# A change to a kernel

A Trainium2 kernel in raw Bass. Each change is traced through the code before it is run; then its result is given, and at the end why.

## The inputs

The reference program's inputs, by name, type and shape:

~~~text
x: float32 [8, 128, 256]
ctx_2048: float32 [8, 128, 256]
mask_BxS2_bf1: bool [8, 128]
L0_xattn_Wq: float32 [256, 256]
L0_xattn_bq: float32 [256]
L0_xattn_Wkv: float32 [256, 512]
L0_xattn_bkv: float32 [512]
L0_xattn_Wp: float32 [256, 256]
L0_xattn_bp: float32 [256]
L0_ffn_gate_w: float32 [8, 256]
L0_ffn_gate_proj_w: float32 [8, 176, 256]
L0_ffn_up_proj_w: float32 [8, 176, 256]
L0_ffn_down_proj_w: float32 [8, 256, 176]
L0_ffn_shared_gate_proj_w: float32 [704, 256]
L0_ffn_shared_up_proj_w: float32 [704, 256]
L0_ffn_shared_down_proj_w: float32 [256, 704]
L0_ffn_shared_expert_gate_w: float32 [1, 256]
L1_ffn_gate_weight: float32 [32, 256]
L1_ffn_gate_up_proj: float32 [32, 192, 256]
L1_ffn_down_proj: float32 [32, 256, 96]
L1_ffn_similarity: float32 [32, 32]
L2_xattn_ln_w: float32 [256]
L2_xattn_ln_b: float32 [256]
L2_xattn_wq: float32 [2048, 256]
L2_xattn_wq_scale: float32 []
L2_xattn_q_in_scale: float32 [256]
L2_xattn_wqx: float32 [2048, 256]
L2_xattn_wqx_scale: float32 []
L2_xattn_qx_in_scale: float32 [256]
L2_xattn_wk: float32 [1024, 256]
L2_xattn_wk_scale: float32 []
L2_xattn_k_in_scale: float32 [256]
L2_xattn_wv: float32 [1024, 256]
L2_xattn_wv_scale: float32 []
L2_xattn_v_in_scale: float32 [256]
L2_xattn_w_kv_x: float32 [2048, 256]
L2_xattn_qln_w: float32 [128]
L2_xattn_qln_b: float32 [128]
L2_xattn_kln_w: float32 [128]
L2_xattn_kln_b: float32 [128]
L2_xattn_qxln_w: float32 [128]
L2_xattn_qxln_b: float32 [128]
L2_xattn_kxln_w: float32 [128]
L2_xattn_kxln_b: float32 [128]
L2_xattn_wproj: float32 [256, 4096]
L2_xattn_proj_w_scale: float32 []
L2_xattn_proj_in_scale: float32 []
L2_xattn_proj_smooth: float32 [4096]
L2_ffn_Wg: float32 [8, 256, 256]
L2_ffn_Wu: float32 [8, 256, 256]
L2_ffn_Wd: float32 [8, 256, 256]
L2_ffn_Wr: float32 [256, 8]
L2_ffn_temperature: float32 [1]
L3_xattn_Wq: float32 [256, 256]
L3_xattn_Wk: float32 [256, 64]
L3_xattn_Wv: float32 [256, 64]
L3_xattn_Wo: float32 [256, 256]
L3_ffn_router_weight: float32 [64, 256]
L3_ffn_gate_up_proj: float32 [64, 256, 192]
L3_ffn_down_proj: float32 [64, 96, 256]
~~~

## The kernel

This version passes the check below. Parts that the changes do not touch are left out, as marked.

~~~python
from contextlib import ExitStack
import numpy as np
import concourse.bass as bass
from concourse import mybir
F32 = mybir.dt.float32
BF16 = mybir.dt.bfloat16
I16 = mybir.dt.int16
I32 = mybir.dt.int32
U8 = mybir.dt.uint8
U32 = mybir.dt.uint32
ALU = mybir.AluOpType
ACT = mybir.ActivationFunctionType
AX = mybir.AxisListType.X
P = 128
D = 256
KD = D // P
# ... lines 17 to 19 left out
HALF = 512
class Program:
# ... lines 22 to 27 left out
    def credit(self, eng, sem, n):
        cell = self.credits[:, self.n_credits:self.n_credits + 1]
        self.n_credits += 1
        if eng is self.nc.scalar:
            eng.activation(cell, self.ident[:, 0:1], ACT.Copy).then_inc(sem, n)
        else:
            eng.memset(cell, 0.0).then_inc(sem, n)
    def sb(self, name, shape, dt=F32):
        return self.ctx.enter_context(self.nc.sbuf_tensor(name, shape, dt))
# ... lines 37 to 41 left out
    v, piece, heads = pg.nc.vector, 1024, 8
    ch = Chain(None, pg.sem("l2_mean_steps"))
    def beside(dve, c):
        ch.eng = dve
        def mean(dst, rows):
            ch.link(v.tensor_reduce(dst, rows, AX, ALU.add))
            return v.tensor_scalar(dst, dst, heads / piece, None, ALU.mult)
        if c < 6 or 12 <= c < 16:
            half, (i, k) = (0, divmod(c, KD)) if c < 6 else (1, divmod(c - 10, KD))
            if half == 0:
                dve.wait_ge(pg.l2_w_in, 16 * 3)
            else:
                dve.wait_ge(pg.l2_rest_in, 16)
            rows = pg.l2_raw[:, k, i * piece:(i + 1) * piece].rearrange("p (h d) -> p h d", h=heads)
            mean(pg.l2_means[:, half, k, i * heads:(i + 1) * heads], rows).then_inc(pg.l2_mean_in, 1)
        elif c in (16, 18):
            k = (c - 16) // 2
            rows = pg.l2_wx[:, k, 0:piece].rearrange("p (h d) -> p h d", h=heads)
            dst = pg.l2_means[:, 1, k, 0:heads]
            ch.link(mean(dst, rows))
            ch.link(v.tensor_tensor(rows, rows, dst.unsqueeze(2).to_broadcast([P, heads, piece // heads]), ALU.subtract))
    return beside
def l2_split(pg, pool):
    g, piece, heads = pg.nc.gpsimd, 1024, 8
    ch, rest_in, centred = Chain(pool, pg.sem("l2_split_steps")), pg.l2_rest_in, 0
    pool.wait_ge(pg.l2_w_in, 16 * 3)
    for half, sets in enumerate((((K_, 0, 1), (Q_, 1024, 2)), ((V_, 0, 1), (QX, 1024, 2)))):
        if half:
            pool.dma_start(pg.l2_raw[:], pg.dram["l2_w"][:, :, 3072:6144]).then_inc(rest_in, 16)
            pool.wait_ge(rest_in, 16)
        for which, base, n in sets:
            for i in range(n):
                for k in range(KD):
                    at, c = base + i * piece, which * KD + k
                    raw = pg.l2_raw[:, k, at:at + piece]
                    if which == V_:
                        ch.link(g.tensor_scalar(raw, raw, pg.l2_in_scale[:, c:c + 1], None, ALU.mult))
                    else:
                        centred += 1
                        pool.wait_ge(pg.l2_mean_in, centred)
                        for h in range(heads):
                            at_h, m = at + h * P, at // P + h
                            ch.add(g.tensor_scalar(pg.l2_raw[:, k, at_h:at_h + P], pg.l2_raw[:, k, at_h:at_h + P], pg.l2_means[:, half, k, m:m + 1],
                                                   pg.l2_in_scale[:, c:c + 1], ALU.subtract, ALU.mult))
                        ch.wait()
                    for part in range(3):
                        out = pg.l2_w3[:, part, k, 3072 * half + at:3072 * half + at + piece]
                        ch.link(g.tensor_copy(out, raw))
                        if part < 2:
                            ch.link(g.tensor_tensor(raw, raw, out, ALU.subtract))
def clear_semaphores(pg):
    pg.nc.clear_and_free_semaphores(pg.sems)
    pg.sems = []
    pg.nc.all_engine_barrier()
def setup(pg):
    nc = pg.nc
    pg.x = pg.sb("x_res", [P, B, D])
    pg.xn = pg.sb("x_norm", [P, B, D])
    pg.xnT = pg.sb("x_normT", [P, KD, T])
    pg.ident = pg.sb("ident", [P, P])
    pg.identb = pg.sb("identb", [P, P], BF16)
    pg.credits, pg.n_credits = pg.sb("credits", [P, 64]), 0
    pg.zero_row = pg.sb("zero_row", [P, D])
    pg.ctxt = pg.sb("ctx_tok", [P, B, D])
    pg.ctxT = pg.sb("ctxT", [P, KD, T])
    pg.x_in, pg.ctx_in, pg.id_set = (pg.sem(n) for n in ("x_in", "ctx_in", "id_set"))
    id0 = pg.sem("id_zero")
    with ExitStack() as st:
        block = st.enter_context(nc.Block())
        @block.sync
        def _(sp):
            for half in (slice(0, B // 2), slice(B // 2, B)):
                sp.dma_start(pg.x[:, half, :], pg.dram["x"][half].rearrange("b p d -> p b d")).then_inc(pg.x_in, 16)
            sp.dma_start(pg.ctxt[:], pg.dram["ctx"].rearrange("b p d -> p b d")).then_inc(pg.ctx_in, 16)
        @block.gpsimd
        def _(pool):
            nc.gpsimd.memset(pg.ident[:], 0.0).then_inc(id0, 1)
            nc.gpsimd.memset(pg.identb[:], 0.0).then_inc(id0, 1)
            pool.wait_ge(id0, 2)
            for m in (pg.ident, pg.identb):
# ... lines 122 to 127 stand in the diff
        pg.sem(f"{name}_{n}") for n in ("stats", "meanvar", "vareps", "sd", "rstd", "negmean", "xn_act", "xn_dve", "turned", "kept"))
    PAIRS, GROUP = B // 2, B // 2
    with ExitStack() as st:
        stats = st.enter_context(nc.sbuf_tensor(f"{name}_st", [P, B, 6], F32))
        mv = st.enter_context(nc.sbuf_tensor(f"{name}_mv", [P, B, 2], F32))
        rs = st.enter_context(nc.sbuf_tensor(f"{name}_rs", [P, 3, B], F32))
        nb = st.enter_context(nc.sbuf_tensor(f"{name}_nb", [P, GROUP], F32))
        ps = [[st.enter_context(nc.psum_tensor(f"{name}_ps{i}{k}", [P, 2 * P], F32)) for k in range(KD)] for i in range(PAIRS)]
        block = st.enter_context(nc.Block())
        low, high = slice(0, GROUP), slice(GROUP, B)
        if preload is not None:
            @block.sync
            def _(sp):
                preload(sp)
        @block.vector
        def _(dve):
            v = nc.vector
            def spread(tiles):
                for t in tiles:
                    v.bn_stats(stats[:, t, :], src[:, t, :]).then_inc(stats_in, 1)
            def moments(group, tiles):
                for t in tiles:
                    dve.wait_ge(stats_in, t + 1)
                    v.bn_aggr(mv[:, t, :], stats[:, t, :]).then_inc(mean_in, 1)
                dve.wait_ge(mean_in, tiles[-1] + 1)
                if twice:
                    v.tensor_scalar(rs[:, 0, group], mv[:, group, 1], 1.0 + LN_EPS, LN_EPS ** 2, ALU.mult, ALU.add).then_inc(var_in, 1)
                else:
                    v.tensor_scalar(rs[:, 0, group], mv[:, group, 1], LN_EPS, None, ALU.add).then_inc(var_in, 1)
            if name == "l0xn":
                dve.wait_ge(pg.x_in, 16 * 2)
            spread(range(0, 4))
            moments(low, range(0, 4))
            spread(range(4, 6))
            dve.wait_ge(sd_in, 1)
            v.reciprocal(rs[:, 2, low], rs[:, 1, low]).then_inc(rs_in, 1)
            dve.wait_ge(rs_in, 1)
            v.scalar_tensor_tensor(out=nb[:], in0=mv[:, low, 0], scalar=-1.0, in1=rs[:, 2, low], op0=ALU.mult, op1=ALU.mult).then_inc(nb_in, 1)
            spread(range(6, 8))
            moments(high, range(4, 8))
            dve.wait_ge(sd_in, 2)
            v.reciprocal(rs[:, 2, high], rs[:, 1, high]).then_inc(rs_in, 1)
            dve.wait_ge(rs_in, 2)
            for t in range(GROUP, B):
                v.tensor_scalar(pg.xn[:, t, :], src[:, t, :], mv[:, t, 0:1], rs[:, 2, t:t + 1], ALU.subtract, ALU.mult).then_inc(xn_dve, 1)
            for i in range(PAIRS):
                dve.wait_ge(turned, 2 * i + 2)
                v.tensor_copy(pg.xnT[:, 1, 2 * i * P:2 * (i + 1) * P], ps[i][1][:]).then_inc(kept, 1)
        @block.scalar
        def _(act):
            s = nc.scalar
            def centre(t):
                s.activation(pg.xn[:, t, :], src[:, t, :], ACT.Identity, scale=rs[:, 2, t:t + 1], bias=nb[:, t:t + 1]).then_inc(xn_act, 1)
            act.wait_ge(var_in, 1)
            s.activation(rs[:, 1, low], rs[:, 0, low], ACT.Sqrt).then_inc(sd_in, 1)
            act.wait_ge(nb_in, 1)
            for t in range(3):
                centre(t)
            act.wait_ge(var_in, 2)
            s.activation(rs[:, 1, high], rs[:, 0, high], ACT.Sqrt).then_inc(sd_in, 1)
            centre(3)
            for i in range(PAIRS):
                act.wait_ge(turned, 2 * i + 1)
# ... lines 191 to 196 stand in the diff
                        t = 2 * i + j
                        if k == 0:
                            if t < GROUP:
                                pe.wait_ge(xn_act, t + 1)
                            else:
# ... lines 202 to 207 stand in the diff
    def __init__(self, eng, sem):
        self.eng, self.sem, self.n, self.base = eng, sem, 0, 0
    def add(self, ins):
        self.n += 1
        ins.then_inc(self.sem, 1)
    def wait(self):
        self.eng.wait_ge(self.sem, self.base + self.n)
    def link(self, ins):
        self.add(ins)
        self.wait()
def ffn_block(pg, name, E, rows, scratch, weights, n_chunks, ahead, tiles, segments, pool_last, allocate, pool_prog, act_prog, vector_prog, pe_prog,
              sp_prog=None, beside=None):
    nc = pg.nc
    moving = isinstance(tiles, int)
    SW, SH = ahead + 2, ahead + 1
    w, w_in = pg.expert_w, pg.expert_w_in
    class R:
        pass
    r = R()
    r.name, r.E, r.pg = name, E, pg
    r.w, r.w_in = pg.router_w, pg.router_w_in
    r.logits, r.steps, r.route, r.turned, r.kept, r.stored, r.consts, r.act_done, r.vec_done, r.pe_done, r.const_steps, r.const_in = (
        pg.sem(f"{name}r_{s}") for s in ("logits", "steps", "route", "turned", "kept", "stored", "consts",
                                         "act_done", "vec_done", "pe_done", "const_steps", "const_in"))
    route_in = [pg.sem(f"{name}e_route_in{j}") for j in range(2)]
    gu_done, silu_done, copied, early_done, mul_done, routed, downs, y_done, added = (
        pg.sem(f"{name}e_{n}") for n in ("gu_done", "silu_done", "copied", "early_done", "mul_done", "routed", "downs", "y_done", "added"))
    with ExitStack() as st:
        def sb(m, shape, dt=F32):
            return st.enter_context(nc.sbuf_tensor(f"{name}r_{m}", shape, dt))
        n_logits = r.w.shape[2]
        r.io = sb("iota", [P, E])
        r.ex = sb("ex", [P, B, E])
        r.cw = sb("cw", [P, B, rows])
        r.best = sb("best", [P, B, 8])
        r.at = sb("at", [P, B, 8], U32)
        r.atf = sb("atf", [P, B, 8])
        r.small = sb("small", [P, 4, B])
        h = st.enter_context(nc.sbuf_tensor(f"{name}e_h", [P, SH, T], F32))
        r.cwT = h[0:rows, ahead, :]
        sil = st.enter_context(nc.sbuf_tensor(f"{name}e_sil", [P, 2, HALF], F32))
        upc = st.enter_context(nc.sbuf_tensor(f"{name}e_up", [P, 2, HALF], F32))
        if name == "l1":
            route = pg.ctxt[:].rearrange("p (a b) d -> p a (b d)", a=2)
        else:
            route = st.enter_context(nc.sbuf_tensor(f"{name}e_route", [P, 2, T], F32))[:]
        y = st.enter_context(nc.psum_tensor(f"{name}e_y", [P, B, D], F32))
        gu = [st.enter_context(nc.psum_tensor(f"{name}e_gu{i}", [P, 2, HALF], F32)) for i in range(2)]
        def bank(i):
            return y[:, 2 * i:2 * i + 2, :].rearrange("p a d -> p (a d)")
        r.lg = bank(0).rearrange("p (b e) -> p b e", e=64)
        r.tp = r.ot = [bank(1), bank(2)]
        r.rows = [bank(3), bank(0)]
        allocate(r, sb)
        block = st.enter_context(nc.Block())
        early = 2 * ahead
        def cols(n):
            return slice((n % 2) * HALF, (n % 2 + 1) * HALF)
        def route_of(c):
            if moving:
                turn = c // 3
                return turn % 2, turn // 2
            at = 0
            for j, count in enumerate(segments):
                at += count
                if c < at:
                    return j, 0
        @block.sync
        def _(sp):
            def spread(at, n):
                return scratch[at:at + n, :].unsqueeze(1).to_broadcast([n, P // n, T])
            def turn_in(turn):
                if turn >= 2:
                    sp.wait_ge(routed, 2 * 3 * (turn - 1))
                sp.dma_start(route[:, turn % 2, :], spread(turn * tiles, tiles)).then_inc(route_in[turn % 2], 16)
            if sp_prog:
                sp_prog(r, sp)
            sp.wait_ge(r.kept, 2)
            sp.dma_start(scratch, r.cwT).then_inc(r.stored, 16)
            sp.wait_ge(r.stored, 16)
            if moving:
                turn_in(0)
                turn_in(1)
            else:
                for j, (at, n) in enumerate(tiles):
                    sp.dma_start(route[:, j, :], spread(at, n)).then_inc(route_in[j], 16)
            for c in range(SW, n_chunks):
                if moving and (c - SW + 1) % 3 == 0:
                    turn_in((c - SW + 1) // 3 + 1)
                sp.wait_ge(downs, c - SW + 1)
                sp.dma_start(w[:, c % SW, :], weights[c]).then_inc(w_in[c % SW], 16)
        @block.gpsimd
        def _(pool):
            pool_prog(r, pool)
            for n in range(early):
                pool.wait_ge(copied, n + 1)
                pool.wait_ge(silu_done, n + 1)
                nc.gpsimd.tensor_tensor(h[:, n // 2, cols(n)], sil[:, n % 2, :], upc[:, n % 2, :], ALU.mult).then_inc(early_done, 1)
            if pool_last:
                pool_last(pg, pool)
        @block.tensor
        def _(pe):
            def up(n):
                c, half = divmod(n, 2)
                pe.wait_ge(w_in[c % SW], 16 * (c // SW) + 16)
                if n >= 2 and n - 2 < early:
                    pe.wait_ge(copied, n - 1)
                    pe.wait_ge(silu_done, n - 1)
                elif n >= 2:
                    pe.wait_ge(mul_done, n - 2 - early + 1)
                for m in range(2):
                    for k in range(KD):
                        last = nc.tensor.matmul(gu[half][:, m, :], w[:, c % SW, (2 * k + m) * P:(2 * k + m + 1) * P],
                                                pg.xnT[:, k, cols(n)], start=(k == 0), stop=(k == KD - 1))
                last.then_inc(gu_done, 1)
            def down(c):
                pe.wait_ge(routed, 2 * c + 2)
                for t in range(B):
                    last = nc.tensor.matmul(y[:, t, :], h[:, c % SH, t * P:(t + 1) * P], w[:, c % SW, WG:CHUNK],
                                            start=(c == 0 and t % 2 == 0), stop=False, skip_group_check=True)
                    if c == n_chunks - 1 and t % 2:
                        last.then_inc(y_done, 1)
                if c < n_chunks - 1:
                    last.then_inc(downs, 1)
            filled = [0]
            def fill(n):
                for _ in range(n):
                    up(filled[0])
                    filled[0] += 1
            r.fill_pe = fill
            pe.wait_ge(r.w_in, 16)
            for t in range(B):
                for k in range(KD):
                    last = nc.tensor.matmul(r.lg[:, t, 0:n_logits], pg.xnT[:, k, t * P:(t + 1) * P], r.w[:, k, :],
                                            start=(k == 0), stop=(k == KD - 1))
            last.then_inc(r.logits, 1)
            pe_prog(r, pe)
            pe.wait_ge(r.route, 1)
            for g in range(2):
                for i in range(4):
                    last = nc.tensor.transpose(r.tp[g][0:rows, i * P:(i + 1) * P], r.cw[:, 4 * g + i, :], pg.ident[:])
                last.then_inc(r.turned, 1)
            fill(early - filled[0])
            pe.wait_ge(r.kept, 2)
            for c in range(n_chunks):
                if c + ahead < n_chunks:
# ... lines 354 to 359 stand in the diff
            filled = [0]
            def silu(n):
                act.wait_ge(gu_done, n + 1)
                if 2 <= n < early + 2:
                    act.wait_ge(early_done, n - 1)
                if n < early:
                    s.activation(upc[:, n % 2, :], gu[n % 2][:, 1, :], ACT.Copy).then_inc(copied, 1)
                s.activation(sil[:, n % 2, :], gu[n % 2][:, 0, :], ACT.Silu).then_inc(silu_done, 1)
            def fill(n):
                for _ in range(n):
                    silu(filled[0])
                    filled[0] += 1
            r.fill_act = fill
            act_prog(r, act)
            for g in range(2):
                act.wait_ge(r.turned, g + 1)
                s.activation(r.cwT[:, g * HALF:(g + 1) * HALF], r.tp[g][0:rows, :], ACT.Copy).then_inc(r.kept, 1)
            for n in range(filled[0], 2 * n_chunks):
                silu(n)
        @block.vector
        def _(dve):
            v = nc.vector
            vector_prog(r, dve, Chain(dve, r.steps))
            def multiply(n):
                c = n // 2
                dve.wait_ge(silu_done, n + 1)
                if n % 2 == 0 and c >= SH:
                    dve.wait_ge(downs, c - SH + 1)
                v.tensor_tensor(h[:, c % SH, cols(n)], sil[:, n % 2, :], gu[n % 2][:, 1, :], ALU.mult).then_inc(mul_done, 1)
            def weigh(c):
                buf, use = route_of(c)
                dve.wait_ge(route_in[buf], 16 * use + 16)
                for n in (2 * c, 2 * c + 1):
                    if n < early:
                        dve.wait_ge(early_done, n + 1)
                    else:
                        dve.wait_ge(mul_done, n - early + 1)
                    v.tensor_tensor(h[:, c % SH, cols(n)], h[:, c % SH, cols(n)], route[:, buf, cols(n)], ALU.mult).then_inc(routed, 1)
            for c in range(n_chunks):
                weigh(c)
                if c + ahead < n_chunks:
                    multiply(2 * (c + ahead))
                    multiply(2 * (c + ahead) + 1)
                if beside:
                    beside(dve, c)
            for b in range(4):
                dve.wait_ge(y_done, b + 1)
                v.tensor_tensor(pg.x[:, 2 * b:2 * b + 2, :], pg.x[:, 2 * b:2 * b + 2, :], y[:, 2 * b:2 * b + 2, :], ALU.add).then_inc(added, 1)
            dve.wait_ge(added, 4)
def soft_vector(r, dve, ch):
    v, E = r.pg.nc.vector, r.E
    wide = [P, B, E]
    ch.link(v.tensor_reduce(r.small[:, 0, :], r.lg[:, :, 0:E], AX, ALU.max))
    v.tensor_tensor(r.ex[:], r.lg[:, :, 0:E], r.small[:, 0, :].unsqueeze(2).to_broadcast(wide), ALU.subtract).then_inc(r.vec_done, 1)
    dve.wait_ge(r.act_done, 2)
    ch.link(v.tensor_reduce(r.small[:, 1, :], r.ex[:], AX, ALU.add))
    ch.link(v.reciprocal(r.small[:, 2, :], r.small[:, 1, :]))
    ch.link(v.tensor_tensor(r.ex[:], r.ex[:], r.small[:, 2, :].unsqueeze(2).to_broadcast(wide), ALU.mult))
def best_vector(r, ch, src):
    v = r.pg.nc.vector
    for t in range(B):
        ch.add(v.max(r.best[:, t, :], src[:, t, :]))
    ch.wait()
    for t in range(B):
        ch.add(v.max_index(r.at[:, t, :], r.best[:, t, :], src[:, t, :]))
    ch.wait()
    ch.link(v.tensor_copy(r.atf[:], r.at[:]))
def two_best(r, dve, ch, src, one):
    v = r.pg.nc.vector
    wide = [P, B, r.E]
    best_vector(r, ch, src)
    dve.wait_ge(r.consts, 1)
    for j in range(2):
        ch.add(v.tensor_tensor(one[:, j], r.io[:].unsqueeze(1).to_broadcast(wide), r.atf[:, :, j:j + 1].to_broadcast(wide), ALU.is_equal))
    ch.wait()
    ch.link(v.tensor_tensor(one[:, 0], one[:, 0], one[:, 1], ALU.add))
def iota_pool(r, pool):
    r.pg.nc.gpsimd.iota(r.io[:], [[1, r.E]], 0, 0, allow_small_or_imprecise_dtypes=True).then_inc(r.consts, 1)
def exp_scalar(r, act):
    act.wait_ge(r.vec_done, 1)
# ... lines 440 to 458 left out
def router_l1(pg, scratch, *args):
# ... lines 460 to 481 left out
    def pe_prog(r, pe):
        r.fill_pe(2)
        pe.wait_ge(r.vec_done, 2)
        for g in range(2):
            for i in range(4):
                last = nc.tensor.transpose(r.ot[g][:, i * P:(i + 1) * P],
                                           r.one[:, 4 * g + i, S:K, :].rearrange("p k e -> p (k e)"), pg.ident[:])
# ... lines 489 to 614 left out
def attention_l1(pg):
# ... lines 616 to 621 left out
    with ExitStack() as st:
        def sb(m, shape, dt=F32):
            return st.enter_context(nc.sbuf_tensor(f"l1x_{m}", shape, dt))
        def psum(m, shape, dt=F32):
            return st.enter_context(nc.psum_tensor(f"l1x_{m}", shape, dt))
# ... lines 627 to 637 left out
        on = sb("on", [P, 2, D])
# ... lines 639 to 689 left out
        def _(pe):
            def score(q, pr):
                b, par = divmod(q, 2)
                ps = freed(pe, "s", q, pr)
# ... lines 694 to 696 left out
                for mh in range(2):
                    for jj in range(2):
                        rows = slice(32 * (2 * pr + jj), 32 * (2 * pr + jj) + 32)
                        last = nc.tensor.matmul(ps[:, jj, mh * D:(mh + 1) * D], qm[rows, par, b, mh * P:(mh + 1) * P], cb[rows, par, b, :],
                                                start=True, stop=True)
                last.then_inc(scores, 1)
            def turn_max(q):
# ... lines 704 to 706 left out
                for mh in range(2):
                    last = nc.tensor.transpose(nmT[:, mh * P:(mh + 1) * P], nm[:, q % 2, mh, :], pg.ident[:])
                last.then_inc(nm_turned, 1)
            def shift(q, pr):
                b, par = divmod(q, 2)
                ps = freed(pe, "t", q, pr)
                if pr == 0:
                    pe.wait_ge(augmented, q + 1)
                for nh in range(2):
                    for jj in range(2):
                        rows = slice(32 * (2 * pr + jj), 32 * (2 * pr + jj) + 32)
                        last = nc.tensor.matmul(ps[:, jj, nh * D:(nh + 1) * D], cb[rows, par, b, nh * P:(nh + 1) * P], qa[rows, par, :],
# ... lines 719 to 748 left out
        def _(act):
# ... lines 750 to 754 left out
            for q in range(Q):
                for pr in range(2):
# ... lines 757 to 759 left out
                    ps = ring[slot_of["t", q, pr] % 3]
                    nc.scalar.activation(pT[:, q % 2, 2 * pr:2 * pr + 2].rearrange("p j k n -> p (j k n)"),
                                         ps[:].rearrange("p j n -> p (j n)"), ACT.Exp).then_inc(exped, 1)
        @block.vector
        def _(dve):
# ... lines 765 to 771 left out
            def top(q, pr):
                par = q % 2
                z = C * (1 - par)
                ps = ring[slot_of["s", q, pr] % 3]
                out = nm[:, par].rearrange("p m (j r) -> p j m r", r=32)[:, 2 * pr:2 * pr + 2, :, z]
                dve.wait_ge(scores, 2 * q + pr + 1)
                v.tensor_reduce(out, ps[:].rearrange("p j (m n) -> p j m n", m=2), AX, ALU.max, negate=True).then_inc(maxed, 1)
# ... lines 779 to 806 left out
def attention_l3(pg, pre):
# ... lines 808 to 814 left out
    with ExitStack() as st:
        def sb(m, shape, dt=F32):
            return st.enter_context(nc.sbuf_tensor(f"l3x_{m}", shape, dt))
        def psum(m, shape, dt=F32):
            return st.enter_context(nc.psum_tensor(f"l3x_{m}", shape, dt))
# ... lines 820 to 837 left out
        on = sb("on", [P, 2, D])
# ... lines 839 to 874 left out
        def _(pe):
# ... lines 876 to 890 left out
            def score(b, pr):
                ps = freed(pe, "s", b, pr)
                if b == 0 and pr == 0:
                    pe.wait_ge(s["proj_kept"], kept_after[-1])
                for j in range(J):
                    for jj in range(2):
                        g = 2 * pr + jj
                        last = nc.tensor.matmul(ps[:, jj, tile(j)], qT[rows(g), j, tile(b)], kT[rows(g), tile(b)], start=True, stop=True)
                last.then_inc(s["scores"], 1)
            def turn_max(b):
# ... lines 901 to 903 left out
                for j in range(J):
                    last = nc.tensor.transpose(nmT[:, tile(j)], nm[:, b % 2, j, :], pg.ident[:])
                last.then_inc(s["nm_turned"], 1)
            def shift(b, pr):
                ps = freed(pe, "t", b, pr)
                pe.wait_ge(s["augmented"], b + 1)
                for jj in range(2):
                    g = 2 * pr + jj
                    last = nc.tensor.matmul(ps[:, jj, :], kT[rows(g), tile(b)], qa[rows(g), b % 2].rearrange("p j q -> p (j q)"), start=True, stop=True)
# ... lines 913 to 920 left out
            def turn_back(b):
# ... lines 922 to 924 left out
                for j in range(J):
                    last = nc.tensor.transpose(bk[:, tile(j)], oS[:, b % 2, tile(j)], pg.ident[:])
                last.then_inc(s["o_back"], 1)
            def turn_output(b):
# ... lines 929 to 931 left out
                for k in range(KD):
                    last = nc.tensor.transpose(f[:, tile(k)], on[:, b % 2, tile(k)], pg.ident[:])
# ... lines 934 to 987 left out
        def _(dve):
            vec, ch = nc.vector, Chain(dve, s["steps"])
            ch.link(vec.tensor_reduce(sel[:], pg.ident[:].rearrange("p (g r) -> p r g", r=32), AX, ALU.add))
# ... lines 991 to 999 left out
            def keep(n):
                what, half, j = jobs[n]
                dve.wait_ge(s["proj"], n + 1)
                if what == "q":
                    ps = banks[n % 8].rearrange("p (b q) -> p b q", q=P)
                    vec.scalar_tensor_tensor(out=qT[:, j, half * HALF:(half + 1) * HALF].rearrange("p (b q) -> p b q", q=P), in0=ps, scalar=0.25,
# ... lines 1006 to 1061 left out
def attention_l2(pg, pre):
# ... lines 1063 to 1067 left out
    with outer:
        def ob(m, shape, dt=F32):
            return outer.enter_context(nc.sbuf_tensor(f"l2x_{m}", shape, dt))
# ... lines 1071 to 1079 left out
        with ExitStack() as st:
            def sb(m, shape, dt=F32):
                return st.enter_context(nc.sbuf_tensor(f"l2q_{m}", shape, dt))
# ... lines 1083 to 1159 left out
        with ExitStack() as st:
            def sb(m, shape, dt=F32):
                return st.enter_context(nc.sbuf_tensor(f"l2x_{m}", shape, dt))
            def psum(m, shape, dt=F32):
                return st.enter_context(nc.psum_tensor(f"l2x_{m}", shape, dt))
# ... lines 1165 to 1274 left out
            def _(pe):
                def fn(pi, ai, zi, wi):
                    for t in range(8):
# ... lines 1278 to 1295 left out
                        if job := norm_due(t, 6, pi, ai):
# ... lines 1297 to 1299 left out
                            for j in range(U):
                                last = nc.tensor.transpose(tr[:, j, :], raw[:, u, j, :], pg.ident[:])
                            last.then_inc(s["ln_turned"], 1)
                        if job := due(t, 6, ai, zi, wi):
# ... lines 1304 to 1306 left out
                            for j in range(U):
                                last = nc.tensor.transpose(pt[:, j, :], p[:, a % 2, j, :], pg.ident[:])
# ... lines 1309 to 1443 left out
        for tile, (_, _, source) in zip(self.tiles, self.items):
# ... lines 1445 to 1453 left out
def attention_l0(pg, pre):
# ... lines 1455 to 1458 left out
    with outer:
        def ob(m, shape, dt=F32):
            return outer.enter_context(nc.sbuf_tensor(f"l0x_{m}", shape, dt))
# ... lines 1462 to 1468 left out
        names = ("ctx_turned", "ctx_kept", "proj", "kept", "steps", "v_in", "v_turned", "v_kept", "q_ready", "k_ready", "turned", "aug_kept", "v_ready", "v_zeroed", "aug_zeroed", "x_biased", "q_ints")
        s = {m: pg.sem(f"l0p_{m}") for m in names}
        with ExitStack() as st:
            def sb(m, shape, dt=F32):
                return st.enter_context(nc.sbuf_tensor(f"l0p_{m}", shape, dt))
# ... lines 1474 to 1481 left out
            ps = [st.enter_context(nc.psum_tensor(f"l0p_ps{i}", [P, 512], F32)) for i in range(8)]
# ... lines 1483 to 1496 left out
            def _(pe):
                pe.wait_ge(pre.arrived, 16 * 5)
                def turn_context():
                    pe.wait_ge(pg.ctx_in, 16)
                    for g in range(2):
                        for k in range(KD):
                            for i in range(4):
                                last = nc.tensor.transpose(ps[4 + 2 * g + k][:, i * P:(i + 1) * P], pg.ctxt[:, 4 * g + i, k * P:(k + 1) * P], pg.ident[:])
                            last.then_inc(s["ctx_turned"], 1)
                for n, (src, w) in enumerate(((pg.xnT, wq[:]), (pg.ctxT, wkv[:, :, 0:D]))):
# ... lines 1507 to 1509 left out
                    for i in range(4):
                        for t in (2 * i, 2 * i + 1):
                            for k in range(KD):
                                last = nc.tensor.matmul(ps[4 * n + i][:, (t % 2) * D:(t % 2 + 1) * D], src[:, k, t * P:(t + 1) * P], w[:, k, :],
                                                        start=(k == 0), stop=(k == KD - 1))
                        last.then_inc(s["proj"], 1)
                def project_values():
                    for c in range(KD):
                        for g in range(2):
                            pe.wait_ge(s["kept"], 4 + 2 * c + g + 1)
                            for k in range(KD):
                                last = nc.tensor.matmul(ps[4 + 2 * c + g][:], wkv[:, k, D + c * P:D + (c + 1) * P], pg.ctxT[:, k, g * HALF:(g + 1) * HALF],
                                                        start=(k == 0), stop=(k == KD - 1))
                            last.then_inc(s["proj"], 1)
                for n in range(2):
                    pe.wait_ge(s["aug_zeroed"], n + 1)
                    for h in range(H):
# ... lines 1527 to 1533 left out
                        out = ps[m % 4][:].bitcast(BF16)
# ... lines 1535 to 1541 left out
                for c in range(KD):
                    out = ps[4 + c][:].bitcast(BF16)
# ... lines 1544 to 1547 left out
            def _(act):
                for g in range(2):
                    for k in range(KD):
                        act.wait_ge(s["ctx_turned"], 2 * g + k + 1)
                        nc.scalar.activation(pg.ctxT[:, k, g * HALF:(g + 1) * HALF], ps[4 + 2 * g + k][:], ACT.Copy).then_inc(s["ctx_kept"], 1)
                act.wait_ge(pre.arrived, 16 * 5)
                for m in range(2 * H):
                    act.wait_ge(s["turned"], m + 1)
                    dst, width = ((qT, T), (kT, HALF))[m // H]
                    nc.scalar.activation(dst[:, m % H, :], ps[m % 4][:].bitcast(BF16)[:, 0:width], ACT.Copy).then_inc(s["aug_kept"], 1)
                    if VALUES_AT <= m < VALUES_AT + 4:
                        c, g = divmod(m - VALUES_AT, 2)
                        act.wait_ge(s["proj"], 8 + 2 * c + g + 1)
                        nc.scalar.activation(vT[:, c, g * HALF:(g + 1) * HALF], ps[4 + 2 * c + g][:], ACT.Identity, bias=bv[:, c:c + 1], scale=1.0)\
                            .then_inc(s["v_in"], 1)
            @block.vector
            def _(dve):
# ... lines 1565 to 1569 left out
                for n in range(2):
                    a = qk[:, n].rearrange("p b d -> p (b d)").rearrange("p (n c) -> p n c", c=C)
                    by_tile = a.rearrange("p (h b) c -> p b h c", b=B)
                    for i in range(4):
                        dve.wait_ge(s["proj"], 4 * n + i + 1)
                        vec.tensor_tensor(by_tile[:, 2 * i:2 * i + 2], ps[4 * n + i][:].rearrange("p (t h c) -> p t h c", t=2, c=C),
                                          bias[:, n:n + 1, :].to_broadcast([P, 2, D]).rearrange("p t (h c) -> p t h c", c=C), ALU.add).then_inc(s["kept"], 1)
                    dve.wait_ge(s["kept"], 4 * n + 4)
# ... lines 1578 to 1608 left out
                for c in range(KD):
                    dve.wait_ge(s["v_turned"], c + 1)
                    vec.tensor_copy(v[:, :, 8 * c:8 * c + 8, 0:C], ps[4 + c][:].bitcast(BF16).rearrange("p (t h c) -> p t h c", t=B, c=C))\
# ... lines 1612 to 1615 left out
        N, GROUP, LAG = B * H, 4, 6
        with ExitStack() as st:
            def sb(m, shape, dt=F32):
                return st.enter_context(nc.sbuf_tensor(f"l0m_{m}", shape, dt))
            def psum(m, shape, dt=F32):
                return st.enter_context(nc.psum_tensor(f"l0m_{m}", shape, dt))
# ... lines 1622 to 1629 left out
            on = sb("on", [P, 2, D])
# ... lines 1631 to 1655 left out
            def _(pe):
# ... lines 1657 to 1676 left out
                def turn_back(b):
# ... lines 1678 to 1680 left out
                    for g in range(H // GROUP):
                        last = nc.tensor.transpose(f_ps[:, g * P:(g + 1) * P], oS[:, b % 2, g * P:(g + 1) * P], pg.ident[:])
                    last.then_inc(s["o_back"], 1)
                def turn_output(b):
                    pe.wait_ge(s["scaled"], b + 1)
                    for k in range(KD):
                        last = nc.tensor.transpose(f_ps[:, k * P:(k + 1) * P], on[:, b % 2, k * P:(k + 1) * P], pg.ident[:])
# ... lines 1688 to 1759 left out
def moe_l3(pg, pre, xw, rows):
    nc, E, K, CAP, F = pg.nc, 64, 8, 128, 96
    GROUP, LOADS, AHEAD, FIRST, NY = 4, 6, 16, 8, 4
# ... lines 1763 to 1773 left out
    with ExitStack() as st:
        def sb(m, shape, dt=F32):
            return st.enter_context(nc.sbuf_tensor(f"l3m_{m}", shape, dt))
# ... lines 1777 to 1787 left out
        before = sb("before", [P, P], BF16)
# ... lines 1789 to 1809 left out
        ps = [st.enter_context(nc.psum_tensor(f"l3m_ps{i}", [P, HALF], F32)) for i in range(8)]
        x_ps, gu_ps, h_ps, y_ps = ps[0:2], ps[2:4], ps[4:6], ps[6:8]
# ... lines 1812 to 1864 left out
        def _(pe):
# ... lines 1866 to 1877 left out
            for g in range(2):
                for i in range(4):
                    last = nc.tensor.transpose(key_ps[g][:, i * P:(i + 1) * P], key[:, 4 * g + i, :], pg.ident[:])
                last.then_inc(s["turned"], 1)
            pe.wait_ge(s["listed"], 1)
            for g in range(2):
                rows = slice(64 * g, 64 * g + 64)
                last = nc.tensor.matmul(list_ps[rows, 0:E], lst[rows, :], pg.ident[rows, rows], start=True, stop=True)
            last.then_inc(s["list_turned"], 1)
            def turn_x(e):
# ... lines 1888 to 1890 left out
                for k in range(KD):
                    last = nc.tensor.transpose(x_ps[e % 2][:, k * P:(k + 1) * P], xg[:, e % AHEAD, k * P:(k + 1) * P], pg.ident[:])
# ... lines 1893 to 1903 left out
            def turn_h(e):
# ... lines 1905 to 1907 left out
                nc.tensor.transpose(h_ps[e % 2][0:F, 0:P], h[:, e % 2, :], pg.ident[:]).then_inc(s["h_turned"], 1)
# ... lines 1909 to 2023 left out
        pg = Program(nc, ctx, dram, out)
# ... lines 2025 to 2027 left out
        pg.l2_kv = nc.dram_tensor("l2_kv", (4 * B, P, 512), F32, kind="Internal").ap()
        pg.l3_rows = nc.dram_tensor("l3_rows", (8 * T + 4 * P, D), F32, kind="Internal").ap()
        pg.rows_zeroed = nc.alloc_semaphore(name="l3_rows_zeroed")
# ... lines 2031 to 2086 left out
def ffn_chunks(gate, up, down, group, per):
    E, F, _ = gate.shape
# ... lines 2089 to 2092 left out
    gu = np.stack([g, u], 1).reshape(-1, 2, 128, 2, 128)
    gu = gu.transpose(0, 4, 3, 1, 2).reshape(-1, 128, 512)
    return np.concatenate([gu, d], 2)
def layout(v):
# ... lines 2097 to 2133 left out
    gu = v["L3_ffn_gate_up_proj"].reshape(64, 2, 128, 192).transpose(0, 2, 1, 3).reshape(64, 128, 384)
    down = np.concatenate([v["L3_ffn_down_proj"], np.zeros((64, 32, 256), np.float32)], 1)
    a["l3_moe"] = np.concatenate([gu, down], 2).reshape(16, 4, 128, 640).transpose(0, 2, 1, 3).reshape(16, 128, 2560)
# ... lines 2137 to 2150 left out
~~~

## The check

Each version is built for the chip and then run in the instruction-level simulator with its race detector on. The run must end, and the outputs must be finite and agree with the reference within bounds. A version can fail by a data race, a semaphore race, a deadlock, NaN or inf, wrong values, a read of memory that it has not written, or a refusal by the build. The simulator fills memory that was never written with NaN and refuses most reads of bytes that still belong to an earlier tile. The race detector takes semaphore waits and drains, with what follows from them, as order. Queue order serves between TensorE's matmuls and transposes, except in the row-tile case below; on another engine it does not order a compute instruction's write after an earlier compute instruction's read, whatever the distance. It also counts as data races, when nothing orders them, two engines on one PSUM bank and 32-partition quadrant, reads included; two matmuls from different row tiles of one tiling mode into one bank and quadrant; and two Pool instructions in which different Q7 cores both read or both write the same 16 partitions, the cores being counted from each operand's start partition. A wait on an engine's compute instruction covers its earlier compute instructions. Most reads of SBUF or PSUM bytes last written under another tensor's name are refused, padding included.

## Change 1, to the kernel above

~~~diff
--- before.py
+++ after.py
@@ -122,6 +122,9 @@
                 nc.gpsimd.affine_select(out=m[:], in_=m[:], compare_op=ALU.not_equal, fill=1.0, base=0,
                                         pattern=[[-1, P]], channel_multiplier=1).then_inc(pg.id_set, 1)
             nc.gpsimd.memset(pg.zero_row[:], 0.0).then_inc(id0, 1)
+def keep_busy(pg, unread, n):
+    for _ in range(n):
+        pg.nc.tensor.matmul(unread, pg.ident[:], pg.ident[:], start=True, stop=True)
 def norm(pg, name, src, preload=None, twice=False):
     nc = pg.nc
     stats_in, mean_in, var_in, sd_in, rs_in, nb_in, xn_act, xn_dve, turned, kept = (
@@ -191,6 +194,7 @@
                 s.activation(pg.xnT[:, 0, 2 * i * P:2 * (i + 1) * P], ps[i][0][:], ACT.Copy).then_inc(kept, 1)
         @block.tensor
         def _(pe):
+            keep_busy(pg, ps[0][0][:, 0:P], 8)
             for i in range(PAIRS):
                 for k in range(KD):
                     for j in range(2):
@@ -202,6 +206,9 @@
                                 pe.wait_ge(xn_dve, t - GROUP + 1)
                         last = nc.tensor.transpose(ps[i][k][:, j * P:(j + 1) * P], pg.xn[:, t, k * P:(k + 1) * P], pg.ident[:])
                     last.then_inc(turned, 1)
+                if i == PAIRS - 1:
+                    pe.wait_ge(kept, KD)
+                keep_busy(pg, ps[(i + 1) % PAIRS][0][:, 0:P], 2)
 WG = 4 * P
 CHUNK = WG + D
 class Chain:
@@ -354,6 +361,7 @@
                     up(2 * (c + ahead))
                     up(2 * (c + ahead) + 1)
                 down(c)
+            keep_busy(pg, gu[0][:, 0, 0:P], 8)
         @block.scalar
         def _(act):
             s = nc.scalar
~~~

### Trace

1. The hunks, in order.
   - `keep_busy` is a new helper: n fp32 matmuls of `pg.ident` by `pg.ident` into `unread`, with no increment.
   - The norm PE start puts 8 of them into `ps[0][0][:, 0:P]`.
   - The end of each norm trip i puts 2 into `ps[(i + 1) % PAIRS][0][:, 0:P]`; at i = 3, `pe.wait_ge(kept, KD)`, which is 2, stands before them.
   - The end of the FFN PE program puts 8 into `gu[0][:, 0, 0:P]`.

2. Legality. Each operand is an SBUF [128,128] fp32 tile, and the output is 128 fp32 columns of PSUM, 512 bytes inside one bank. `start=True` clears written-bits and overwrites. There is no new allocation. These operands are ordinary for TensorE.

3. Are `ps[i][0]` and `ps[i][1]` in one bank? Each is [P, 256] fp32, 1 KiB. The passing code lets PE write `ps[i][1]` while ACT, released at `turned` 2i+1, reads `ps[i][0]`. A shared bank would already be a conflict under the check, so the eight tensors must occupy eight banks.

4. Norm start. Is `ident` ready for the 8 early matmuls? It is written by `affine_select`, which increments `id_set`. The norm chain to the first transpose waits on `xn_act`, which leads back to `x_in` and never to `id_set`. The old transpose also read `pg.ident`, so its order must come from the block end or from unprinted lines before the norm. That order seems to cover PE's first instruction too, though the boundary itself is not printed. The same boundary must separate these early writes from readers of the previous block's PSUM; the lines that would settle this are left out.

5. Norm trips 0 to 2. The fillers go to `ps[1][0]`, `ps[2][0]` and `ps[3][0]`. At i = 0, `ps[1][0]` is not yet read: ACT's copy 1 waits for `turned` 3, reached only after trip 1's k = 0 transposes. Those transposes follow on the same engine and overwrite columns 0:128. PE writes land in issue order, as the Trainium skill's PSUM page states. i = 1 and i = 2 go the same way, so no stale value survives.

6. Norm trip 3. The filler returns to `ps[0][0]`, which ACT's copy 0 reads: `s.activation(pg.xnT[:, 0, ...], ps[i][0][:], ACT.Copy).then_inc(kept, 1)`. Does `kept >= 2` imply that this copy is finished? DVE increments the same semaphore: `v.tensor_copy(pg.xnT[:, 1, ...], ps[i][1][:]).then_inc(kept, 1)`. There are four increments from each engine, eight in all.

7. Which increments can meet the value 2? ACT's copies 0 and 1 wait for `turned` 1 and 3; DVE's copies 0 and 1 wait for `turned` 2 and 4. By the end of trip 3, PE has issued all transposes and `turned` can reach 8. The pairs (ACT 0, DVE 0), (ACT 0, ACT 1) and (DVE 0, DVE 1) are all admissible. Neither engine waits on the other between these copies.

8. Could something earlier force ACT's copy 0? PE's last waits are `xn_act` 4 and `xn_dve` 4. `xn_act` 4 covers `centre(3)`, which ACT issues before copy 0, so it does not cover the copy. DVE 0 and 1 may therefore release PE while ACT still reads `ps[0][0]`. The wait is a partial count over two unordered producers, met by different increments. The write into a bank under ACT's read is its consequence. This does not close.

9. FFN end. Is `gu[0]` still read? The last `down(c)` waits `routed` 2c+2, from DVE's `weigh(c)`. That weigh waits `mul_done` for the last products, and each `multiply` waits `silu_done`. So ACT's and DVE's last reads of `gu[0]` precede the final down matmuls and hence the fillers. DVE's closing adds read `y`, in other banks. This place is ordered.

10. Hang check: `kept` 2 is reachable, since the copies depend only on `turned` increments already issued before the wait. The fillers carry no increments, so no other count shifts.

11. Weighing. Values should stay right on a usual schedule, because ACT's copy 0 is normally early. The fault in the order is the `kept` wait, whose value 2 can be met by increments of ACT or of DVE. It is met at the wait, before the dependent PSUM write into `ps[0][0]`, so a semaphore race is forecast ahead of the data race that it permits.

Verdict before the run: it fails with a semaphore race (chance of passing: 9 in 100).

### Result

The version failed with a semaphore race.

~~~text
SemaphoreRace: PE (I-198) waits for semaphore $115 l0xn_kept >= 2, which can be met by Activation (I-150) (incremented it to 1), DVE (I-131) (incremented it to 2) and also by Activation (I-150) (incremented it to 1), Activation (I-152) (incremented it to 3): on hardware the wait may pass after either.
~~~

## Trying a fix

Step 7 found it: `l0xn_kept >= 2` can be met by ACT's I-150 and DVE's I-131, or by ACT's I-150 and I-152. A repair must count both engines in full, `KD * PAIRS` = 8; that needs no new semaphore.

~~~diff
--- before.py
+++ after.py
@@ -208,5 +208,5 @@
                     last.then_inc(turned, 1)
                 if i == PAIRS - 1:
-                    pe.wait_ge(kept, KD)
+                    pe.wait_ge(kept, KD * PAIRS)
                 keep_busy(pg, ps[(i + 1) % PAIRS][0][:, 0:P], 2)
 WG = 4 * P
~~~

Eight is every increment of `kept`, so one set alone meets the wait, and ACT's read of `ps[0][0]` is in it. All eight `turned` increments are issued before the wait, so it cannot deadlock. The fillers stay, though the last two now follow all copies. The remaining risk is a hidden fault in a later norm, at a block boundary that is not printed, or at the FFN's end, where `routed` appears to order the reads of `gu[0]`. Chance of passing: 88 in 100.

The patched version passed the check.

The run confirms that the wait for eight passes the check; the patched version was not run on a chip. The patch cures the fault but orders more than the filler needs, since all eight copies now precede it. "A repair must count both engines in full" is too strong: a semaphore that only ACT increments, waited to 1, would cover copy 0.

## Why change 1 failed

The rule comes from the check's race detector. An increment that a wait for at least a count did not count is safe when it is ordered after the wait, or after the increments counted. Here DVE's first increment is ordered after neither when ACT's first two supply the count.

Before the change no such wait was needed in the norm: PE wrote nothing into `ps[0][0]` after its transposes.

On a chip, a late ACT copy in the failing version could meet the filler in its bank; the Trainium skill's PSUM page describes such a collision as an error with wrong reads. That is not run.

The trace in hindsight. The forecast was right. Steps 6, 7 and 8 decided it and hold: two unordered producers feed `kept`, and `xn_act` 4 does not cover ACT's copy. Step 4 rested on left-out lines for `id_set` and the previous block's PSUM; the patched version keeps the starting fillers and passes, which settles that doubt for the check. It also keeps the fillers of trips 0 to 2 and the FFN fillers, supporting steps 5 and 9. The dependent write of step 11 remains in the patched version, and the full count orders it after ACT's copy 0.

To carry over. When a wait uses a semaphore that two engines increment, list every combination of increments that reaches its value. If each increment adds 1, as here, and one left out of a combination is ordered neither after the wait nor after the increments counted, that is already the fault, even where each combination includes the access the wait is meant to cover.
